# A change to a kernel

A Trainium2 kernel in raw Bass. Each change is traced through the code before it is run; then its result is given, and at the end why.

## The inputs

The reference program's inputs, by name, type and shape:

~~~text
L0_attn_x: float32 [4, 512, 128]
L0_attn_W_qkv: float32 [4, 128, 3072]
L0_attn_W_r: float32 [4, 128, 1024]
L0_attn_W_o: float32 [4, 1024, 128]
L0_attn_u: float32 [16, 64]
L0_attn_v: float32 [16, 64]
L0_attn_ln1_g: float32 [4, 128]
L0_attn_ln1_b: float32 [4, 128]
L0_attn_W_ff1: float32 [4, 128, 512]
L0_attn_b_ff1: float32 [4, 512]
L0_attn_W_ff2: float32 [4, 512, 128]
L0_attn_b_ff2: float32 [4, 128]
L0_attn_ln2_g: float32 [4, 128]
L0_attn_ln2_b: float32 [4, 128]
L0_ffn_gate_wi: float32 [128, 512]
L0_ffn_gate_bi: float32 [512]
L0_ffn_gate_wo: float32 [512, 128]
L0_ffn_gate_bo: float32 [128]
L0_ffn_exp_wi: float32 [8, 128, 512]
L0_ffn_exp_bi: float32 [8, 512]
L0_ffn_exp_wo: float32 [8, 512, 128]
L0_ffn_exp_bo: float32 [8, 128]
L0_c: float32 [4, 128]
L0_wmod: float32 [128, 768]
~~~

## The kernel

This version passes the check below. Parts that the changes do not touch are left out, as marked.

~~~python
import collections
from contextlib import ExitStack
import numpy as np
import concourse.bass as bass
from concourse import mybir
F32 = mybir.dt.float32
F32R = mybir.dt.float32r
U32 = mybir.dt.uint32
I32 = mybir.dt.int32
ALU = mybir.AluOpType
ACT = mybir.ActivationFunctionType
AX_X = mybir.AxisListType.X
P = 128
EPS = 1e-5
SELU_SCALE = 1.0507009873554805
SELU_ALPHA = 1.6732632423543772
def wait_alone(engine, signal, value):
    engine.wait_ge(signal, value)
    engine.nop(nofuse=True)
def places(fills, first_bank):
    on, found = [0, 0], {}
    for n, key in enumerate(fills):
        bank = (n + first_bank) % 2
# ... lines 24 to 26 left out
def adaln_block(nc, x_d, wqkv_d, wr_d, wo_d, u_d, uv_d, ln1g_d, ln1b_d, wf1_d, bf1_d, wf2_d, bf2_d, ln2g_d, ln2b_d,
                gwi_d, gbi_d, gwo_d, gbo_d, ew_d, ewo_d, c_d, wmod_d, rt_d, out_d):
    B, S, D = x_d.shape
    L, _, QKV = wqkv_d.shape
    HD = QKV // 3
    DH = 64
    PAIRS = HD // P
    DF = wf1_d.shape[2]
    FT = DF // P
    E, _, WW = ew_d.shape
    KT = S // P
    NT = B * KT
    STEPS = PAIRS * 2 * KT
    QS = DH ** -0.5
    HEADS = 2 * PAIRS
    STEPS = PAIRS * KT
    LAST = PAIRS - 1
    QR = 32
    MOVED = 16 * KT * KT // 2
# ... lines 46 to 49 left out
    for n, key in ((17, ("h1", 0)), (18, ("f1", 0)), (19, ("f1", 1)), (21, ("f1", 2)), (22, ("f1", 3)), (23, ("f2", 0)),
                   (25, ("h", 0)), (26, ("f2", 1))):
# ... lines 52 to 56 left out
    FIRST, FIRST_ON = places([("kr", i) for i in range(L * PAIRS)] + [("c", 0), ("k", 0), ("q", 0), ("v", 0)], 0)
    BODY, BODY_ON = places([key for keys in FILLS_AT for key in keys], len(FIRST) % 2)
    END, END_ON = places([("h1", 0)] + [("f1", f) for f in range(FT)] + [("f2", 0), ("f2", 1)], 0)
    FILLS = len(BODY)
    ITEMS = L * B
    assert FILLS % 2 == 0 and len(FIRST) % 2 == 0 and PAIRS % 2 == 0
    assert B & (B - 1) == 0 and L & (L - 1) == 0 and FT == 4
    LOG_B = B.bit_length() - 1
    GT = 2 * P
# ... lines 66 to 71 stand in the diff
    LOADS_O = 8
    ctx = ExitStack()
    with ctx:
        def sb(name, shape, dt=F32):
            return ctx.enter_context(nc.sbuf_tensor(name, shape, dt))
        def ps(name, banks=1):
            return ctx.enter_context(nc.psum_tensor(name, [P, banks * 512], F32))
        def sem(name):
            return ctx.enter_context(nc.semaphore(name))
        X = sb("X", [P, NT * D])
        H = sb("H", [P, (B + 1) * KT * D])
        HTC = sb("HTC", [P, S])
        MOD = sb("MOD", [P, B, 3 * D])
        CT = sb("CT", [P, B])
        CE = sb("CE", [P, B])
        CB = sb("CB", [P, B, P])
        WM = sb("WM", [P, 6 * D])
        WQKV = sb("WQKV", [P, QKV])
        WP = sb("WP", [P, PAIRS * D + DF + FT * D + LNP * D])
        WO = WP[:, 0:PAIRS * D].rearrange("p (a d) -> p a d", d=D)
# ... lines 92 to 95 left out
        U = sb("U", [P, PAIRS])
        ident = sb("ident", [P, P])
        QH = sb("QH", [P, 2, S], F32R)
# ... lines 99 to 107 stand in the diff
        VV = sb("VV", [P, 4, KT, P])
        PR = sb("PR", [P, 4, 2, S])
        TR = sb("TR", [P, 2, KT, 2 * KT, KT, QR])
        PT = sb("PT", [P, 2, KT, 2, KT, P])
        VEC = sb("VEC", [P, 2, S])
        F = sb("F", [P, FT, S])
        Y = sb("Y", [P, KT, D])
        Z = sb("Z", [P, KT, D])
        YT = sb("YT", [P, S])
        ST = sb("ST", [P, NT, 6])
        MV = sb("MV", [P, NT, 2])
        VE = sb("VE", [P, NT])
        RS = sb("RS", [P, NT])
        HALF = sb("HALF", [P, NT])
        MIN = sb("MIN", [P, 4, 2])
        SUM = sb("SUM", [P, 4, 2])
        RC = sb("RC", [P, 4, 2])
        tr0 = TR[:, 0].rearrange("p a b c d -> p (a b c d)")
        tr1 = TR[:, 1].rearrange("p a b c d -> p (a b c d)")
        pt0 = PT[:, 0].rearrange("p a b c d -> p (a b c d)")
        pr = PR[:, :, :, :].rearrange("p a b c -> p (a b c)")
        WR = tr0.rearrange("p (l n) -> p l n", l=L)
        RT = tr1[:, 0:S]
        KRS = PT[:, :].rearrange("p s i h k n -> p (s i h k n)").rearrange("p (l a n) -> p l a n", l=2, a=PAIRS)
# ... lines 132 to 156 stand in the diff
            flat = tr1[:, at:at + n]
            at += n
# ... lines 159 to 161 left out
        HIT, SEEN, MARK = small(2, KT * 2, E), small(2, 2 * KT + 1, E), small(KT * 2, E)
        RANK, SPOT, SPOTU, SHARE = small(KT, E), small(KT * 2), small(B, KT * 2).bitcast(U32), small(B, KT, 2)
        BASE, FIRST_BASE, COUNT, ENDS = small(E), small(E), small(E), small(E)
        STEP, EDGE, UPTO, WORK = small(THRESHOLDS), small(E, THRESHOLDS), small(E, E), small(E, E)
# ... lines 166 to 169 left out
        BEYOND, DEST = (small(GROUPS, 2).bitcast(U32) for n in range(2))
        TABLE, BEHIND = small(2, GROUPS).bitcast(I32), small(E).bitcast(I32)
        assert at <= 8 * KT * P
        TOP = sb("TOP", [P, KT, 8])
        TIX = sb("TIX", [P, KT, 8], U32)
        TIF = sb("TIF", [P, KT, 8])
        WS = sb("WS", [P, KT, 2])
        IOTA = sb("IOTA", [P, E])
        ZERO = sb("ZERO", [P, 2 * RW])
        SB = [ps(f"SB{i}", 2) for i in range(2)]
        PVB, OAC = ps("PVB"), ps("OAC")
        PJ = [ps(f"PJ{i}") for i in range(2)]
        FB = [SB[i // 2][:, i % 2 * 512:i % 2 * 512 + 512] for i in range(4)]
        ld_x, ld_c, ld_k, ld_moe, ld_ewo = (sem(n) for n in ("ld_x", "ld_c", "ld_k", "ld_moe", "ld_ewo"))
        ld_w = [sem(f"w{i}") for i in range(3)]
        ld_r = sem("ld_r")
        ld_kr = [sem(f"kr{i}") for i in range(2)]
        ld_o, ld_wo, ld_rt, ld_h = (sem(n) for n in ("ld_o", "ld_wo", "ld_rt", "ld_h"))
        ld_t = [sem(f"t{i}") for i in range(2)]
        ident_ok = sem("ident_ok")
        dve_ok = sem("dve_ok")
        var_ok, rstd_ok = sem("var_ok"), sem("rstd_ok")
        exp_c, cb_ok, mod_ok, mod_in = sem("exp_c"), sem("cb_ok"), sem("mod_ok"), sem("mod_in")
        norm_ok, tr_ok, tr_in = sem("norm_ok"), sem("tr_ok"), sem("tr_in")
        wc_ok, htc_ok, zero_ok = sem("wc_ok"), sem("htc_ok"), sem("zero_ok")
        ks_ok, kh_ok, k_ok, ql_ok = (sem(n) for n in ("ks_ok", "kh_ok", "k_ok", "ql_ok"))
# ... lines 196 to 199 left out
        fill_ok = sem("fill_ok")
        bank_in = [sem(f"bank{i}_in") for i in range(2)]
        score_ok, min_ok, exp_ok, rec_ok, prob_ok = (sem(n) for n in ("score_ok", "min_ok", "exp_ok", "rec_ok", "prob_ok"))
        turn_ok = sem("turn_ok")
        mv_in = [[sem(f"mv{i}{half}_in") for half in "ab"] for i in range(2)]
        act_ok = sem("act_ok")
        pv_ok, vec_in, o_ok, o_in = (sem(n) for n in ("pv_ok", "vec_in", "o_ok", "o_in"))
# ... lines 207 to 220 stand in the diff
            return it * FILLS + len(FIRST)
        def on_bank_before(k, it):
            return it * (FILLS // 2) + (FIRST_ON[k] + 1)
# ... lines 224 to 233 left out
        def _(sp):
# ... lines 235 to 338 left out
            sp.wait_ge(turn_ok, ITEMS * STEPS + 2)
            sp.wait_ge(pv_ok, ITEMS * PAIRS + 1)
            move(LAST)
            sp.wait_ge(ld_kr[0], 16 * (2 + ITEMS * PAIRS // 2))
# ... lines 343 to 352 stand in the diff
                         ZERO[:, 0:2 * D].unsqueeze(1).to_broadcast([P, NT * P // P, 2 * D])).then_inc(clear_out, 16)
            clear(rows_d[E * CAPACITY:, :])
            sp.wait_ge(behind_ok, 1)
            for e in range(E):
                at = sp.value_load(BEHIND[0:1, e:e + 1], min_val=0, max_val=E * CAPACITY - GT)
                clear(rows_d[bass.ds(at, GT), :])
            sp.wait_ge(table_ok, 1)
            for i in range(2):
# ... lines 361 to 372 stand in the diff
                sp.dma_start(SLOT[:, b].rearrange("p t k d -> p t (k d)"),
                             slots_d[2 * b * S:2 * (b + 1) * S, :].rearrange("(t p k) d -> p t (k d)", p=P, k=2)).then_inc(ld_s[b], 16)
# ... lines 375 to 379 left out
        def _(pool):
            nc.gpsimd.memset(ident[:, :], 0.0).then_inc(ident_ok, 1)
            pool.wait_ge(ident_ok, 1)
            nc.gpsimd.affine_select(out=ident[:, :], in_=ident[:, :], compare_op=ALU.not_equal, fill=1.0, base=0,
                                    pattern=[[-1, P]], channel_multiplier=1).then_inc(ident_ok, 1)
            nc.gpsimd.iota(IOTA[:, :], [[1, E]], base=0, channel_multiplier=0,
                           allow_small_or_imprecise_dtypes=True).then_inc(ident_ok, 1)
            nc.gpsimd.memset(ZERO[:, :], 0.0)
# ... lines 388 to 396 stand in the diff
                wait_alone(pool, bank_in[k], on_bank[k] + m)
                nc.gpsimd.tensor_tensor(KS[:, :], KS[:, :], KR[:, p % 2, :], ALU.add).then_inc(ks_ok, 1)
# ... lines 399 to 414 left out
            def affine(n, it, slot, params):
                y, z = Y[:, :, :], Z[:, :, :]
                a = LN[:, n, :].unsqueeze(1).to_broadcast([P, KT, D])
                if n == 0:
                    wait_alone(pool, ld_o, params)
                    wait_alone(pool, yn_ok, it + 1)
                    nc.gpsimd.tensor_tensor(y, y, a, ALU.mult).then_inc(ys_ok, 1)
                elif n == 1:
                    wait_alone(pool, ys_ok, it + 1)
                    nc.gpsimd.tensor_tensor(y, y, a, ALU.add).then_inc(h1_ok, 1)
                elif n == 2:
                    wait_alone(pool, zn_ok, it + 1)
                    nc.gpsimd.tensor_tensor(z, z, a, ALU.mult).then_inc(zs_ok, 1)
                elif n == 3:
                    wait_alone(pool, zs_ok, it + 1)
                    h = H[:, bass.ts(slot, S)].rearrange("p (t d) -> p t d", d=D)
                    nc.gpsimd.tensor_tensor(h, z, a, ALU.add).then_inc(h2_ok, 1)
# ... lines 432 to 436 left out
            with pool.Fori(0, ITEMS) as it:
# ... lines 438 to 443 left out
                for n in range(STEPS):
# ... lines 445 to 454 left out
                    if n in RSTD_AT:
                        rstd(it * 2 + 2 + RSTD_AT[n], KT)
                    for i in AFFINE:
# ... lines 458 to 468 stand in the diff
            pool.wait_ge(const_ok, 1)
            nc.gpsimd.affine_select(out=BEFORE, in_=ONES, compare_op=ALU.is_gt, fill=0.0, base=0,
# ... lines 471 to 487 stand in the diff
                for t in range(KT):
                    for k in range(2):
# ... lines 490 to 503 left out
        def _(act):
# ... lines 505 to 546 left out
            with act.Fori(0, ITEMS) as it:
# ... lines 548 to 550 left out
                for n in range(STEPS):
# ... lines 552 to 563 left out
                    if on_act_probs(n - 1):
                        act.wait_ge(rec_ok, steps + (n + 1))
                        for h in range(2):
                            pr = PR[:, (n - 1) % 4, h, :]
                            ins = nc.scalar.mul(pr, pr, RC[:, (n - 1) % 4, h:h + 1])
# ... lines 569 to 584 stand in the diff
                    act.wait_ge(e1_ok, j + 1)
                    act.wait_ge(eh_ok, j + 1)
                    for kind, out, signal in ((ACT.Exp, EX, ee_ok), (ACT.Relu, RL, er_ok)):
# ... lines 588 to 594 stand in the diff
                act.wait_ge(share_ok, B)
                for t in range(KT):
                    ins = nc.scalar.mul(SLOT[:, b, t, 0, :], SLOT[:, b, t, 0, :], SHARE[:, b, t, 0:1])
                ins.then_inc(part_ok, 1)
# ... lines 599 to 613 stand in the diff
                                           RS[:, t:t + 1], ALU.subtract, ALU.mult)
                link(last)
            def row(ap):
                return ap.unsqueeze(1).to_broadcast([P, KT, D])
            def tk(ap):
                return ap.rearrange("p (t d) -> p t d", d=D)
            def chain(base):
                n = [0]
                def link(ins):
                    n[0] += 1
                    ins.then_inc(dve_ok, 1)
                    if isinstance(base, int):
                        dve.wait_ge(dve_ok, base + n[0])
                    else:
                        wait_alone(dve, dve_ok, base + n[0])
                return link, n
            link, n0 = chain(0)
            dve.wait_ge(exp_c, 1)
            link(v.tensor_scalar(CE[:, :], CE[:, :], 1.0, None, ALU.add))
# ... lines 633 to 667 stand in the diff
            link(v.tensor_tensor(UV[:, 1, :], UV[:, 1, :], UV[:, 0, :], ALU.subtract))
            link(v.tensor_scalar(UV[:, 1, :], UV[:, 1, :], -QS, None, ALU.mult))
            dve.wait_ge(ld_r, 16)
            for l in range(L):
                link(v.tensor_tensor(WRV, WR[:, l, :], UV[:, 1, :], ALU.mult))
# ... lines 673 to 679 stand in the diff
            v.memset(PR[:, :, :, :].rearrange("p a b c -> p (a b c)"), 0.0)
            v.memset(SUM[:, :, :], 1.0)
# ... lines 682 to 689 left out
            for n in range(4):
                last = v.memset(ONE[32 * n:32 * n + 1, :].bitcast(F32), 1.0)
            last.then_inc(zero_ok, 1)
# ... lines 693 to 703 stand in the diff
                    link(last)
                elif n in (2, 6):
                    for t in range(KT):
                        last = v.bn_aggr(MV[:, t, :], ST[:, t, :])
                    link(last)
                    v.tensor_scalar(VE[:, 0:KT], MV[:, 0:KT, 1], EPS, None, ALU.add).then_inc(var_ok, 1)
                elif n == 0:
                    dve.wait_ge(o_ok, it + 1)
# ... lines 712 to 718 stand in the diff
                    last.then_inc((yn_ok, zn_ok)[n == 8], 1)
                elif n in (4, 7):
                    i = n == 7
                    m, k, _ = table["f2", i]
                    r = slice(2 * i, 2 * i + 2)
                    dve.wait_ge(fill_ok, fills + m)
                    v.tensor_tensor(Z[:, r, :], PJ[k][:, i * 256:i * 256 + 256].rearrange("p (t d) -> p t d", d=D),
                                    LN[:, 4, :].unsqueeze(1).to_broadcast([P, 2, D]), ALU.add).then_inc(bank_in[k], 1)
                    if i:
                        for j in range(2):
                            wait_alone(dve, bank_in[table["f2", j][1]], bank_total(table, ("f2", j)))
# ... lines 730 to 772 left out
            for n in range(STEPS - 2, STEPS):
                turn(n, (ITEMS - 1) * (STEPS - PAIRS), (ITEMS - 1) * PAIRS, (ITEMS - 1) * (PAIRS // 2 * MOVED))
            def add_branch(b):
# ... lines 776 to 810 stand in the diff
                v.tensor_scalar(e, e, 1.0, -1.0, ALU.min, ALU.add).then_inc(et_ok, 1)
            def selu(j, hidden):
# ... lines 813 to 816 left out
            def gate_tiles(b):
                for f in range(FT):
                    j = b * FT + f
                    capped(j)
                    if f >= 1:
                        selu(j - 1, HID[:, b % 2, f - 1, :])
                if b >= 2:
                    dve.wait_ge(e2_ok, b - 1)
# ... lines 825 to 838 stand in the diff
                for k in range(2):
                    last = v.tensor_tensor(hit[:, :, k, :], TIF[:, :, k:k + 1].to_broadcast([P, KT, E]),
                                           IOTA[:, :].unsqueeze(1).to_broadcast([P, KT, E]), ALU.is_equal)
                link(last)
                v.tensor_tensor(SEEN[:, b % 2, KT:2 * KT, :], hit[:, :, 0, :], hit[:, :, 1, :], ALU.add).then_inc(seen_ok, 1)
                link(v.tensor_tensor(WS[:, :, 0:1], TOP[:, :, 0:1], TOP[:, :, 1:2], ALU.add))
# ... lines 845 to 851 stand in the diff
                v.tensor_tensor(BASE, BASE, ranks[:, KT * E:(KT + 1) * E], ALU.add).then_inc(rk_in, 1)
                mark, hit = (at.rearrange("p (t k) e -> p t k e", k=2) for at in (MARK, HIT[:, b % 2]))
                for k in range(2):
                    last = v.tensor_tensor(mark[:, :, k, :], hit[:, :, k, :], RANK, ALU.mult)
# ... lines 856 to 869 stand in the diff
            link(v.tensor_tensor(EDGE, COUNT.unsqueeze(2).to_broadcast([P, E, THRESHOLDS]),
                                 STEP.unsqueeze(1).to_broadcast([P, E, THRESHOLDS]), ALU.is_gt))
# ... lines 872 to 900 left out
                    selu(B * FT + 2 * i + half, HIDG[:, i % 2, 2 * half:2 * half + 2, :].rearrange("p f n -> p (f n)"))
            def products(i):
# ... lines 903 to 910 stand in the diff
                ins.then_inc(ey_ok, 1)
            rows_turned(0)
# ... lines 913 to 920 left out
            for b in range(B):
                dve.wait_ge(part_ok, b + 1)
                for t in range(KT):
                    last = v.scalar_tensor_tensor(out=SLOT[:, b, t, 0, :], in0=SLOT[:, b, t, 1, :], scalar=SHARE[:, b, t, 1:2],
# ... lines 925 to 931 stand in the diff
            mm = nc.tensor.matmul
            def mod_rows(n):
                for b in range(B):
                    i = n * B + b
                    if i >= 2:
                        pe.wait_ge(mod_in, i - 1)
                    mm(PJ[b % 2][:, 0:3 * D], CB[:, b, :], WM[:, n * 3 * D:(n + 1) * 3 * D], start=True, stop=True
                       ).then_inc(mod_ok, 1)
            def transposes(bank, src):
                for t in range(KT):
                    last = nc.tensor.transpose(bank[:, t * P:(t + 1) * P], src[:, t * P:(t + 1) * P], ident[:, :])
                return last
# ... lines 944 to 1027 left out
            with pe.Fori(0, ITEMS) as it:
# ... lines 1029 to 1037 left out
                for n in range(STEPS):
# ... lines 1039 to 1042 left out
                    for key in FILLS_AT[n]:
# ... lines 1044 to 1060 left out
                        if key[0] == "v":
                            if p == 3:
                                pe.wait_ge(ld_wo, layers + 16)
                                pe.wait_ge(o_in, it + 2)
# ... lines 1065 to 1137 stand in the diff
                for f in range(FT):
# ... lines 1139 to 1153 stand in the diff
                    for f in range(FT):
                        last = mm(PJ[i % 2][:, h * P:(h + 1) * P], HIDG[:, i % 2, f, h * P:(h + 1) * P],
                                  weights[:, bass.ds(e * FT * D + f * D, D)], start=(f == 0), stop=(f == FT - 1))
# ... lines 1157 to 1172 left out
    B, S, D = a["L0_attn_x"].shape
    L = a["L0_attn_W_qkv"].shape[0]
    FT = a["L0_attn_b_ff1"].shape[1] // P
    E = a["L0_ffn_exp_bi"].shape[0]
# ... lines 1177 to 1201 left out
~~~

## The check

Each version is built for the chip and then run in the instruction-level simulator with its race detector on. The run must end, and the outputs must be finite and agree with the reference within bounds. A version can fail by a data race, a semaphore race, a deadlock, NaN or inf, wrong values, a read of memory that it has not written, or a refusal by the build. The simulator fills memory that was never written with NaN and refuses most reads of bytes that still belong to an earlier tile. The race detector takes semaphore waits and drains, with what follows from them, as order. Queue order serves between TensorE's matmuls and transposes, except in the row-tile case below; on another engine it does not order a compute instruction's write after an earlier compute instruction's read, whatever the distance. It also counts as data races, when nothing orders them, two engines on one PSUM bank and 32-partition quadrant, reads included; two matmuls from different row tiles of one tiling mode into one bank and quadrant; and two Pool instructions in which different Q7 cores both read or both write the same 16 partitions, the cores being counted from each operand's start partition. A wait on an engine's compute instruction covers its earlier compute instructions. Most reads of SBUF or PSUM bytes last written under another tensor's name are refused, padding included.

## Change 1, to the kernel above

~~~diff
--- before.py
+++ after.py
@@ -66,6 +66,7 @@
     CAPACITY = NT * P + GT
     GROUPS = (2 * NT * P - E) // GT + E
     RW = D + 4
+    NS = 6
     NOWHERE = 2.0 ** 17
     THRESHOLDS = NT * P // GT
     LNP = 5
@@ -99,9 +100,10 @@
         QL = sb("QL", [P, 2, S], F32R)
         KH = sb("KH", [P, 2, S], F32R)
         KL = sb("KL", [P, 2, S], F32R)
-        KR = sb("KR", [P, 2, S])
-        KS = sb("KS", [P, S])
-        QF = sb("QF", [P, S])
+        KK = sb("KK", [P, 4 * S])
+        KR = KK[:, 0:2 * S].rearrange("p (a s) -> p a s", a=2)
+        KS = KK[:, 2 * S:3 * S]
+        QF = KK[:, 3 * S:4 * S]
         ONE = sb("ONE", [P, P], F32R)
         CRP = sb("CRP", [P, 2, S], F32R)
         WC = sb("WC", [P, L, HEADS])
@@ -132,25 +134,30 @@
         UV = pr[:, 0:2 * HD].rearrange("p (a b) -> p a b", a=2)
         WRV = pr[:, 2 * HD:3 * HD]
         TERM_HIGH, TERM_LOW = (F[0:L * HEADS, n, :].bitcast(F32R) for n in range(2))
-        EWO = tr0.rearrange("p (e f d) -> p e f d", e=E, f=FT)
-        WT = pr[:, 0:4 * WW].rearrange("p (s c) -> p s c", s=4)
-        HID = PT[:, 1].rearrange("p a b c d -> p (a b c d)").rearrange("p (s f n) -> p s f n", s=2, f=FT)
-        HT = pt0[:, 0:B * S]
-        EX = pt0[:, B * S:B * S + FT * S].rearrange("p (f n) -> p f n", f=FT)
-        RL = F
-        ROW = [at[:, n:n + 2 * KT * RW].rearrange("p (t k c) -> p t k c", t=KT, k=2)
-               for at in (WQKV, WP) for n in (0, 2 * KT * RW)]
-        GR = WQKV[:, 0:8 * RW].rearrange("p (s h c) -> p s h c", s=4, h=2)
-        SLOT = HID.rearrange("p s f n -> p (s f n)").rearrange("p (b t k d) -> p b t k d", b=B, t=KT, k=2)
+        HID = tr0.rearrange("p (s f n) -> p s f n", s=2, f=FT)
+        EX = pr[:, 0:FT * S].rearrange("p (f n) -> p f n", f=FT)
+        RL = KK[:, :].rearrange("p (f n) -> p f n", f=FT)
+        MOD2 = WQKV[:, 0:B * 3 * D].rearrange("p (b n) -> p b n", b=B)
+        at = B * 3 * D
+        GWI = WQKV[:, at:at + DF]
+        GWO = WQKV[:, at + DF:at + DF + FT * D].rearrange("p (f d) -> p f d", f=FT)
+        at += DF + FT * D
+        GBO = WQKV[:, at:at + D]
+        GBI = WQKV[:, at + D:at + D + FT]
+        HT = [VV[:, 0].rearrange("p t d -> p (t d)"), VV[:, 1].rearrange("p t d -> p (t d)"), HTC[:, :],
+              VV[:, 2].rearrange("p t d -> p (t d)")]
+        YG = CB
+        EWO = pt0.rearrange("p (e f d) -> p e f d", e=E, f=FT)
+        pt1 = PT[:, 1].rearrange("p a b c d -> p (a b c d)")
+        ROW = [at.rearrange("p (t k c) -> p t k c", t=KT, k=2)
+               for at in [pt1[:, n * 2 * KT * RW:(n + 1) * 2 * KT * RW] for n in range(3)] + [WP[:, 0:2 * KT * RW]]]
+        WT = pt1[:, 0:NS * WW].rearrange("p (s c) -> p s c", s=NS)
+        GR = F[:, :, :].rearrange("p f n -> p (f n)")[:, 0:2 * NS * RW].rearrange("p (s h c) -> p s h c", s=NS, h=2)
         HIDG = HID.rearrange("p s f n -> p s (f n)")[:, :, 0:FT * GT].rearrange("p s (f n) -> p s f n", f=FT)
         XT = YT[:, :].rearrange("p (s n) -> p s n", s=2)
         OUTR = [at[:, 2 * n:2 * n + 2, :] for at in (Z, Y) for n in range(2)]
-        GWI = tr1[:, 0:DF]
-        GWO = tr1[:, DF:DF + FT * D].rearrange("p (f d) -> p f d", f=FT)
-        at = DF + FT * D
-        GBO = tr1[:, at:at + D]
-        GBI = tr1[:, at + D:at + D + FT]
-        at += D + FT
+        SLOT = tr0.rearrange("p (b t k d) -> p b t k d", b=B, t=KT, k=2)
+        at = 0
         def small(*shape):
             nonlocal at
             n = int(np.prod(shape))
@@ -207,14 +214,14 @@
         yn_ok, ys_ok, h1_ok, zn_ok, zs_ok, h2_ok = (sem(n) for n in ("yn_ok", "ys_ok", "h1_ok", "zn_ok", "zs_ok", "h2_ok"))
         e1_ok, ee_ok, er_ok, et_ok, eh_ok, e2_ok, ey_ok, fin_ok, st_out = (
             sem(n) for n in ("e1_ok", "ee_ok", "er_ok", "et_ok", "eh_ok", "e2_ok", "ey_ok", "fin_ok", "st_out"))
-        const_ok, pj_in, seen_ok, rk_ok, rk_in, mark_ok, spot_ok, share_ok = (
-            sem(n) for n in ("const_ok", "pj_in", "seen_ok", "rk_ok", "rk_in", "mark_ok", "spot_ok", "share_ok"))
+        const_ok, hx_ok, one_ok, og_in, seen_ok, rk_ok, rk_in, mark_ok, spot_ok, share_ok = (
+            sem(n) for n in ("const_ok", "hx_ok", "one_ok", "og_in", "seen_ok", "rk_ok", "rk_in", "mark_ok", "spot_ok", "share_ok"))
         table_ok, xt_ok, behind_ok, clear_out, part_ok = (
             sem(n) for n in ("table_ok", "xt_ok", "behind_ok", "clear_out", "part_ok"))
         slot_out = [sem(f"slot{i}_out") for i in range(4)]
         ld_s = [sem(f"s{i}") for i in range(B)]
         rows_out = [sem(f"rows{i}_out") for i in range(2)]
-        ld_g = [sem(f"g{i}") for i in range(4)]
+        ld_g = [sem(f"g{i}") for i in range(NS)]
         rows_d = nc.dram_tensor("expert_rows", [E * CAPACITY + GT, RW], F32).ap()
         slots_d = nc.dram_tensor("slots", [2 * NT * P, D], F32).ap()
         def fills_before(it):
@@ -343,10 +350,13 @@
             sp.wait_ge(ld_kr[1], 16 * (1 + ITEMS * PAIRS // 2))
             for i in range(2):
                 sp.wait_ge(ld_t[i], 16 * (1 + ITEMS * PAIRS // 2))
-            sp.wait_ge(o_ok, ITEMS + 1)
+            for i in range(3):
+                sp.wait_ge(ld_w[i], 16 * (L + 1))
+            sp.wait_ge(fill_ok, fills_before(ITEMS))
             for dst, src in ((GWI, gwi_d), (GWO, gwo_d.rearrange("(a p) d -> p a d", p=P)), (GBI, gbi_d),
                              (GBO, gbo_d.partition_broadcast(P))):
                 sp.dma_start(dst, src).then_inc(ld_moe, 16)
+            sp.wait_ge(pv_ok, ITEMS * PAIRS + 3)
             for e in range(E):
                 sp.dma_start(EWO[:, e], ewo_d[e].rearrange("(a p) d -> p a d", p=P)).then_inc(ld_ewo, 16)
             sp.dma_start(slots_d.rearrange("(p a h) d -> p a (h d)", p=P, h=2),
@@ -361,12 +371,12 @@
                 sp.wait_ge(rows_out[i], 16 * 2 * KT * (B // 2))
             sp.wait_ge(clear_out, 16 * (E + 2))
             for i in range(GROUPS):
-                if i >= 4:
-                    sp.wait_ge(ey_ok, i - 3)
+                if i >= NS:
+                    sp.wait_ge(ey_ok, i - NS + 1)
                 e = sp.value_load(TABLE[0:1, 0, i:i + 1], min_val=0, max_val=E - 1)
-                sp.dma_start(WT[:, i % 4, :], ew_d[bass.ds(e, 1)].rearrange("o p c -> p (o c)")).then_inc(ld_g[i % 4], 16)
+                sp.dma_start(WT[:, i % NS, :], ew_d[bass.ds(e, 1)].rearrange("o p c -> p (o c)")).then_inc(ld_g[i % NS], 16)
                 at = sp.value_load(TABLE[0:1, 1, i:i + 1], min_val=0, max_val=E * CAPACITY)
-                sp.dma_start(GR[:, i % 4], rows_d[bass.ds(at, GT), :].rearrange("(h p) c -> p h c", p=P)).then_inc(ld_g[i % 4], 16)
+                sp.dma_start(GR[:, i % NS], rows_d[bass.ds(at, GT), :].rearrange("(h p) c -> p h c", p=P)).then_inc(ld_g[i % NS], 16)
             for i in range(4):
                 sp.wait_ge(slot_out[i], 32 * ((GROUPS - 1 - i) // 4 + 1))
             for b in range(B):
@@ -388,9 +398,10 @@
             nc.gpsimd.memset(HALF[:, :], -0.5).then_inc(ident_ok, 1)
             nc.gpsimd.memset(tr1[:, S:], 0.0)
             pool.wait_ge(ident_ok, 4)
-            def rstd(n, tiles):
+            def rstd(n, tiles, first=0):
                 pool.wait_ge(var_ok, n)
-                nc.gpsimd.tensor_tensor(RS[:, 0:tiles], VE[:, 0:tiles], HALF[:, 0:tiles], ALU.pow).then_inc(rstd_ok, 1)
+                r = slice(first, first + tiles)
+                nc.gpsimd.tensor_tensor(RS[:, r], VE[:, r], HALF[:, r], ALU.pow).then_inc(rstd_ok, 1)
             def sum_k(p, pairs, loads, table, on_bank):
                 _, k, m = table["k", p]
                 wait_alone(pool, ld_kr[p % 2], loads + (p // 2 + 1) * 16)
@@ -458,11 +469,24 @@
                         if AFFINE[i] == n:
                             affine(i, it, slot, params)
             probs(STEPS - 1, (ITEMS - 1) * STEPS)
-            rstd(2 * L * B + 2, KT)
+            def row(b, i):
+                return MOD2[:, b, i * D:(i + 1) * D].unsqueeze(1).to_broadcast([P, KT, D])
+            rstd(2 * L * B + 2, NT - KT, KT)
+            pool.wait_ge(rstd_ok, 2 * L * B + 2)
+            for t in range(NT - KT):
+                last = nc.gpsimd.tensor_scalar(H[:, t * D:(t + 1) * D], X[:, t * D:(t + 1) * D], MV[:, KT + t, 0:1],
+                                               RS[:, KT + t:KT + t + 1], ALU.subtract, ALU.mult)
+            last.then_inc(hx_ok, 1)
+            pool.wait_ge(one_ok, 1)
+            pool.wait_ge(hx_ok, 1)
+            hs = [H[:, b * S:(b + 1) * S].rearrange("p (t d) -> p t d", d=D) for b in range(B)]
+            for b in range(B - 1):
+                nc.gpsimd.tensor_tensor(hs[b], hs[b], row(b, 1), ALU.mult).then_inc(hx_ok, 1)
+            for b in range(B - 1):
+                pool.wait_ge(hx_ok, b + 2)
+                nc.gpsimd.tensor_tensor(hs[b], hs[b], row(b, 0), ALU.add).then_inc(norm_ok, 1)
+            rstd(2 * L * B + 3, KT)
             for i in range(2):
-                affine(i, ITEMS, B - 1, (L + 1) * (16 * LOADS_O))
-            rstd(2 * L * B + 3, KT)
-            for i in range(2, 4):
                 affine(i, ITEMS, B - 1, (L + 1) * (16 * LOADS_O))
             pool.wait_ge(o_ok, ITEMS + 1)
             nc.gpsimd.memset(ONES, 1.0).then_inc(const_ok, 1)
@@ -471,17 +495,20 @@
                                     pattern=[[1, P]], channel_multiplier=-1).then_inc(const_ok, 1)
             nc.gpsimd.iota(NTH, [[1, GROUPS]], base=0, channel_multiplier=0, allow_small_or_imprecise_dtypes=True)
             nc.gpsimd.iota(PLACE, [[P, 2]], base=0, channel_multiplier=1, allow_small_or_imprecise_dtypes=True).then_inc(const_ok, 1)
-            rstd(2 * L * B + 4, NT)
-            for i in range(3):
-                pool.wait_ge(ld_w[i], 16 * (L + 1))
-            for b in range(B):
+            def copies(b):
                 pool.wait_ge(norm_ok, B + b + 1)
                 nc.gpsimd.memset(ROW[b][:, :, :, D + 1:], 0.0)
-                h = H[:, b * S:(b + 1) * S].rearrange("p (t d) -> p t d", d=D)
                 for k in range(2):
-                    nc.gpsimd.tensor_copy(ROW[b][:, :, k, 0:D], h)
+                    nc.gpsimd.tensor_copy(ROW[b][:, :, k, 0:D], hs[b])
                 nc.gpsimd.iota(ROW[b][:, :, :, D].bitcast(U32), [[2 * P, KT], [1, 2]], base=2 * b * S, channel_multiplier=2
                                ).then_inc(mark_ok, 1)
+            for b in range(B - 1):
+                copies(b)
+            rstd(2 * L * B + 4, KT)
+            for i in range(2, 4):
+                affine(i, ITEMS, B - 1, (L + 1) * (16 * LOADS_O))
+            rstd(2 * L * B + 5, KT)
+            copies(B - 1)
             for b in range(B):
                 pool.wait_ge(mark_ok, b + 1)
                 pool.wait_ge(spot_ok, b + 1)
@@ -569,16 +596,26 @@
                         ins.then_inc(act_ok, 1)
             for p in range(PAIRS, PAIRS + 3):
                 take_vec(p - 3, (ITEMS - 1) * PAIRS)
+            def gate_tiles(b):
+                for f in range(FT):
+                    j = b * FT + f
+                    act.wait_ge(e1_ok, j + 1)
+                    act.wait_ge(eh_ok, j + 1)
+                    nc.scalar.activation(EX[:, j % 4, :], FB[j % 4], ACT.Exp, bias=GBI[:, f:f + 1]).then_inc(ee_ok, 1)
+                    nc.scalar.activation(RL[:, j % 4, :], FB[j % 4], ACT.Relu, bias=GBI[:, f:f + 1]).then_inc(er_ok, 1)
+            act.wait_ge(ld_moe, 16 * 4)
+            act.wait_ge(turn_ok, ITEMS * STEPS)
+            for i in range(2):
+                act.wait_ge(ld_kr[i], 16 * (2 - i + ITEMS * PAIRS // 2))
+            act.wait_ge(ks_ok, ITEMS * PAIRS + 1)
+            act.wait_ge(k_ok, ITEMS * PAIRS + 1)
+            act.wait_ge(ql_ok, ITEMS * PAIRS + 1)
+            gate_tiles(0)
             for key in END:
                 if on_act(key):
                     take_fill(key, END, fills_before(ITEMS), 0)
-            act.wait_ge(ld_moe, 16 * 4)
-            for j in range(B * FT):
-                b, f = divmod(j, FT)
-                act.wait_ge(e1_ok, j + 1)
-                act.wait_ge(eh_ok, j + 1)
-                nc.scalar.activation(EX[:, j % 4, :], FB[j % 4], ACT.Exp, bias=GBI[:, f:f + 1]).then_inc(ee_ok, 1)
-                nc.scalar.activation(RL[:, j % 4, :], FB[j % 4], ACT.Relu, bias=GBI[:, f:f + 1]).then_inc(er_ok, 1)
+            for b in range(1, B):
+                gate_tiles(b)
             for i in range(GROUPS):
                 for half in range(2):
                     j = B * FT + 2 * i + half
@@ -588,7 +625,7 @@
                         for c in range(2):
                             cols = slice(c * GT, (c + 1) * GT)
                             ins = nc.scalar.activation(out[:, j % 4, cols], FB[j % 4][:, cols], kind,
-                                                       bias=WT[:, i % 4, DF + 2 * half + c:DF + 2 * half + c + 1])
+                                                       bias=WT[:, i % NS, DF + 2 * half + c:DF + 2 * half + c + 1])
                         ins.then_inc(signal, 1)
             for b in range(B):
                 act.wait_ge(ld_s[b], 16)
@@ -599,15 +636,14 @@
         @block.vector
         def _(dve):
             v = nc.vector
-            def norm_stats(src, tiles, link, n):
+            def norm_stats(src, tiles, link, first=0):
                 for t in range(tiles):
-                    last = v.bn_stats(ST[:, t, :], src[:, t * D:(t + 1) * D])
+                    last = v.bn_stats(ST[:, first + t, :], src[:, t * D:(t + 1) * D])
                 link(last)
                 for t in range(tiles):
-                    last = v.bn_aggr(MV[:, t, :], ST[:, t, :])
+                    last = v.bn_aggr(MV[:, first + t, :], ST[:, first + t, :])
                 link(last)
-                v.tensor_scalar(VE[:, 0:tiles], MV[:, 0:tiles, 1], EPS, None, ALU.add).then_inc(var_ok, 1)
-                wait_alone(dve, rstd_ok, n)
+                v.tensor_scalar(VE[:, first:first + tiles], MV[:, first:first + tiles, 1], EPS, None, ALU.add).then_inc(var_ok, 1)
             def normalise(dst, src, tiles, link):
                 for t in range(tiles):
                     last = v.tensor_scalar(dst[:, t * D:(t + 1) * D], src[:, t * D:(t + 1) * D], MV[:, t, 0:1],
@@ -633,35 +669,34 @@
             link(v.reciprocal(CE[:, :], CE[:, :]))
             link(v.tensor_tensor(CE[:, :], CE[:, :], CT[:, :], ALU.mult))
             v.tensor_copy(CB[:, :, :], CE[:, :].unsqueeze(2).to_broadcast([P, B, P])).then_inc(cb_ok, 1)
-            def take_mod(n):
+            def take_mod(n, mod):
                 for b in range(B):
                     dve.wait_ge(mod_ok, n * B + b + 1)
-                    last = v.tensor_copy(MOD[:, b, :], PJ[b % 2][:, 0:3 * D])
+                    last = v.tensor_copy(mod[:, b, :], PJ[b % 2][:, 0:3 * D])
                     last.then_inc(mod_in, 1)
                 dve.wait_ge(mod_in, (n + 1) * B)
-            def modulated(n, link):
-                norm_stats(X, NT, link, n)
-                normalise(H, X, NT, link)
-                for b in range(B):
+            def modulated(batches, n, mod, link):
+                tiles = KT * len(batches)
+                at = batches[0] * S
+                norm_stats(X[:, at:], tiles, link)
+                wait_alone(dve, rstd_ok, n)
+                normalise(H[:, at:], X[:, at:], tiles, link)
+                for b in batches:
                     h = tk(H[:, b * S:(b + 1) * S])
-                    last = v.scalar_tensor_tensor(out=h, in0=row(MOD[:, b, D:2 * D]), scalar=1.0, in1=h,
+                    last = v.scalar_tensor_tensor(out=h, in0=row(mod[:, b, D:2 * D]), scalar=0.0 if mod is MOD2 else 1.0, in1=h,
                                                   op0=ALU.add, op1=ALU.mult)
                 link(last)
-                for b in range(B):
+                for b in batches:
                     h = tk(H[:, b * S:(b + 1) * S])
-                    v.tensor_tensor(h, h, row(MOD[:, b, 0:D]), ALU.add).then_inc(norm_ok, 1)
-            def take_transposed():
-                for b in range(B):
-                    dve.wait_ge(tr_ok, b + 2)
-                    v.tensor_copy(HT[:, b * S:(b + 1) * S], (PVB, OAC)[b % 2][:, :]).then_inc(tr_in, 1)
-            def signed_gate(link):
-                g = MOD[:, :, 2 * D:3 * D]
+                    v.tensor_tensor(h, h, row(mod[:, b, 0:D]), ALU.add).then_inc(norm_ok, 1)
+            def signed_gate(mod, link):
+                g = mod[:, :, 2 * D:3 * D]
                 a, s = tk(Y[:, :, :].rearrange("p a b -> p (a b)")), tk(Z[:, :, :].rearrange("p a b -> p (a b)"))
                 link(v.scalar_tensor_tensor(out=a, in0=g, scalar=-1.0, in1=g, op0=ALU.mult, op1=ALU.max))
                 link(v.tensor_scalar(a, a, 0.25, None, ALU.max))
                 link(v.tensor_scalar(s, g, 0.0, 2.0, ALU.is_ge, ALU.mult))
                 link(v.scalar_tensor_tensor(out=g, in0=s, scalar=-1.0, in1=a, op0=ALU.add, op1=ALU.mult))
-            take_mod(0)
+            take_mod(0, MOD)
             dve.sem_inc(bank_in[0], 1)
             dve.sem_inc(bank_in[1], 1)
             dve.wait_ge(ld_k, 32)
@@ -673,7 +708,7 @@
                 link(v.tensor_reduce(WC[:, l, :], WRV.rearrange("p (h e) -> p h e", e=DH), AX_X, ALU.add))
             v.tensor_copy(UV[:, 0, 0:1], UV[:, 1, 0:1]).then_inc(wc_ok, 1)
             dve.wait_ge(ld_x, 16)
-            modulated(1, link)
+            modulated(range(B), 1, MOD, link)
             dve.wait_ge(tr_ok, 1)
             v.tensor_copy(HTC[:, :], PVB[:, :]).then_inc(htc_ok, 1)
             v.memset(H[:, B * S:(B + 1) * S], 0.0)
@@ -693,11 +728,11 @@
             dve.wait_ge(zero_ok, 2)
             for signal, n in ((exp_ok, 4), (mv_in[0][0], MOVED), (mv_in[0][1], MOVED), (act_ok, 1), (pv_ok, 1), (o_in, 1), (h2_ok, 1)):
                 dve.sem_inc(signal, n)
-            signed_gate(link)
+            signed_gate(MOD, link)
             before = n0[0]
             LINKS = 4
             y, z = Y[:, :, :].rearrange("p a b -> p (a b)"), Z[:, :, :].rearrange("p a b -> p (a b)")
-            def finish(n, it, slot, link, table, fills):
+            def finish(n, it, slot, link, table, fills, norms=0):
                 if n in (1, 5):
                     for t in range(KT):
                         last = v.bn_stats(ST[:, t, :], (y, z)[n == 5][:, t * D:(t + 1) * D])
@@ -712,7 +747,7 @@
                     v.tensor_tensor(y, OAC[:, :], H[:, bass.ts(slot, S)], ALU.add).then_inc(o_in, 1)
                     wait_alone(dve, o_in, it + 2)
                 elif n in (3, 8):
-                    wait_alone(dve, rstd_ok, it * 2 + (2 if n == 3 else 3))
+                    wait_alone(dve, rstd_ok, it * 2 + (2 if n == 3 else 3) + norms)
                     for t in range(KT):
                         part = (y, z)[n == 8][:, t * D:(t + 1) * D]
                         last = v.tensor_scalar(part, part, MV[:, t, 0:1], RS[:, t:t + 1], ALU.subtract, ALU.mult)
@@ -776,35 +811,30 @@
                 x, branch = tk(X[:, b * S:(b + 1) * S]), tk(H[:, b * S:(b + 1) * S])
                 link(v.tensor_tensor(branch, branch, row(MOD[:, b, 2 * D:3 * D]), ALU.mult))
                 return v.tensor_tensor(x, x, branch, ALU.add)
-            link, n1 = chain(ITEMS * LINKS + before)
-            for b in range(B - 1):
-                add_branch(b)
-            end = (ITEMS + 1) * LINKS + before + B - 1
+            link, n2 = chain(ITEMS * LINKS + before)
             def bank_total(table, key):
                 return on_bank_before(table[key][1], ITEMS) + table[key][2]
-            for n in (0, 1, 2, 3, 4, 7, 5, 6, 8):
-                finish(n, ITEMS, B - 1, link, END, fills_before(ITEMS))
-            wait_alone(dve, h2_ok, ITEMS + 2)
-            link, n2 = chain(end)
-            dve.wait_ge(dve_ok, end)
-            link(add_branch(B - 1))
-            take_mod(1)
-            modulated(2 * L * B + 4, link)
-            take_transposed()
-            dve.wait_ge(tr_in, B)
-            signed_gate(link)
-            dve.wait_ge(ld_moe, 16 * 4)
-            dve.wait_ge(ident_ok, 4)
-            dve.wait_ge(const_ok, 3)
+            def finish_last(*pieces):
+                for n in pieces:
+                    finish(n, ITEMS, B - 1, link, END, fills_before(ITEMS), 1)
+            def take_transposed(b):
+                dve.wait_ge(tr_ok, b + 2)
+                v.tensor_copy(HT[b], PVB[:, :]).then_inc(tr_in, 1)
+            for i in range(3):
+                dve.wait_ge(ld_w[i], 16 * (L + 1))
+            dve.wait_ge(fill_ok, fills_before(ITEMS))
+            for b in range(B - 1):
+                last = add_branch(b)
+            link(last)
+            norm_stats(X, NT - KT, link, KT)
+            take_mod(1, MOD2)
+            one = MOD2[:, :, D:2 * D]
+            v.tensor_scalar(one, one, 1.0, None, ALU.add).then_inc(one_ok, 1)
+            signed_gate(MOD2, link)
+            finish_last(0, 1, 2, 3)
             for signal, n in ((er_ok, 4), (eh_ok, 4)):
                 dve.sem_inc(signal, n)
-            v.tensor_scalar(STEP, IOTA[:, 0:THRESHOLDS], float(GT), None, ALU.mult)
-            v.tensor_scalar(FIRST_BASE, IOTA[:, :], float(CAPACITY), -NOWHERE, ALU.mult, ALU.add)
-            v.tensor_scalar(BASE, IOTA[:, :], float(CAPACITY), -NOWHERE, ALU.mult, ALU.add)
-            v.memset(SEEN.rearrange("p a b c -> p (a b c)"), 0.0)
-            link(v.tensor_tensor(UPTO, IOTA[:, :].unsqueeze(2).to_broadcast([P, E, E]),
-                                 IOTA[:, :].unsqueeze(1).to_broadcast([P, E, E]), ALU.is_ge))
-            y = Y[:, :, :]
+            y = tk(YG[:, :, :].rearrange("p a b -> p (a b)"))
             def capped(j):
                 dve.wait_ge(ee_ok, j + 1)
                 e = EX[:, j % 4, :]
@@ -825,14 +855,14 @@
                 selu(b * FT + FT - 1, HID[:, b % 2, FT - 1, :])
             def best_two(b):
                 dve.wait_ge(e2_ok, b + 1)
-                v.scalar_tensor_tensor(out=y, in0=tk(PJ[b % 2][:, :]), scalar=SELU_SCALE, in1=row(GBO),
-                                       op0=ALU.mult, op1=ALU.add).then_inc(pj_in, 1)
-                wait_alone(dve, pj_in, b + 1)
+                v.scalar_tensor_tensor(out=y, in0=tk(OAC[:, :]), scalar=SELU_SCALE, in1=row(GBO),
+                                       op0=ALU.mult, op1=ALU.add).then_inc(og_in, 1)
+                wait_alone(dve, og_in, b + 1)
                 for t in range(KT):
-                    last = v.max(TOP[:, t, :], Y[:, t, :])
+                    last = v.max(TOP[:, t, :], y[:, t, :])
                 link(last)
                 for t in range(KT):
-                    last = v.max_index(TIX[:, t, :], TOP[:, t, :], Y[:, t, :])
+                    last = v.max_index(TIX[:, t, :], TOP[:, t, :], y[:, t, :])
                 link(last)
                 link(v.tensor_copy(TIF[:, :, :], TIX[:, :, :]))
                 hit = HIT[:, b % 2].rearrange("p (t k) e -> p t k e", k=2)
@@ -845,7 +875,7 @@
                 link(v.reciprocal(WS[:, :, 1:2], WS[:, :, 0:1]))
                 v.tensor_tensor(SHARE[:, b], TOP[:, :, 0:2], WS[:, :, 1:2].to_broadcast([P, KT, 2]), ALU.mult).then_inc(share_ok, 1)
             def positions(b):
-                ranks = (PVB, OAC)[b % 2]
+                ranks = PVB
                 dve.wait_ge(rk_ok, b + 1)
                 link(v.tensor_tensor(RANK, ranks[:, 0:KT * E].rearrange("p (t e) -> p t e", e=E),
                                      BASE.unsqueeze(1).to_broadcast([P, KT, E]), ALU.add))
@@ -856,14 +886,38 @@
                 link(last)
                 link(v.tensor_reduce(SPOT, MARK, AX_X, ALU.add))
                 v.tensor_scalar(SPOTU[:, b, :], SPOT, NOWHERE, None, ALU.add).then_inc(spot_ok, 1)
+            dve.wait_ge(ld_moe, 16 * 4)
+            for half in range(2):
+                dve.wait_ge(mv_in[0][half], (ITEMS * PAIRS // 2 + 1) * MOVED)
+            for b in range(B - 1):
+                take_transposed(b)
             gate_tiles(0)
-            for b in range(B):
-                if b + 1 < B:
-                    gate_tiles(b + 1)
-                if b >= 1:
-                    positions(b - 1)
-                best_two(b)
-            positions(B - 1)
+            finish_last(4, 7, 5, 6)
+            gate_tiles(1)
+            finish_last(8)
+            for half in range(2):
+                dve.wait_ge(mv_in[1][half], (ITEMS * PAIRS // 2 + 1) * MOVED)
+            dve.wait_ge(const_ok, 3)
+            v.tensor_scalar(STEP, IOTA[:, 0:THRESHOLDS], float(GT), None, ALU.mult)
+            v.tensor_scalar(FIRST_BASE, IOTA[:, :], float(CAPACITY), -NOWHERE, ALU.mult, ALU.add)
+            v.tensor_scalar(BASE, IOTA[:, :], float(CAPACITY), -NOWHERE, ALU.mult, ALU.add)
+            v.memset(SEEN.rearrange("p a b c -> p (a b c)"), 0.0)
+            link(v.tensor_tensor(UPTO, IOTA[:, :].unsqueeze(2).to_broadcast([P, E, E]),
+                                 IOTA[:, :].unsqueeze(1).to_broadcast([P, E, E]), ALU.is_ge))
+            best_two(0)
+            wait_alone(dve, h2_ok, ITEMS + 2)
+            link(add_branch(B - 1))
+            modulated([B - 1], 2 * L * B + 5, MOD2, link)
+            gate_tiles(2)
+            positions(0)
+            best_two(1)
+            take_transposed(B - 1)
+            positions(1)
+            gate_tiles(3)
+            best_two(2)
+            positions(2)
+            best_two(3)
+            positions(3)
             dve.wait_ge(rk_in, B)
             v.tensor_scalar(BEHIND, BASE, NOWHERE, None, ALU.add).then_inc(behind_ok, 1)
             link(v.tensor_tensor(COUNT, BASE, FIRST_BASE, ALU.subtract))
@@ -903,8 +957,8 @@
                 if i >= 4:
                     dve.wait_ge(slot_out[i % 4], 32 * (i // 4))
                 dve.wait_ge(e2_ok, B + i + 1)
-                bias = WT[:, i % 4, DF + FT:]
-                v.tensor_tensor(DEST[:, i, :], GR[:, i % 4, :, D].bitcast(U32), BEYOND[:, i, :], ALU.bitwise_or)
+                bias = WT[:, i % NS, DF + FT:]
+                v.tensor_tensor(DEST[:, i, :], GR[:, i % NS, :, D].bitcast(U32), BEYOND[:, i, :], ALU.bitwise_or)
                 ins = v.scalar_tensor_tensor(out=OUTR[i % 4], in0=PJ[i % 2][:, 0:GT].rearrange("p (h d) -> p h d", d=D),
                                              scalar=SELU_SCALE, in1=bias.unsqueeze(1).to_broadcast([P, 2, D]),
                                              op0=ALU.mult, op1=ALU.add)
@@ -925,7 +979,7 @@
                                                   in1=SLOT[:, b, t, 0, :], op0=ALU.mult, op1=ALU.add)
                 link(last)
                 part, x = SLOT[:, b, :, 0, :], tk(X[:, b * S:(b + 1) * S])
-                link(v.tensor_tensor(part, part, row(MOD[:, b, 2 * D:3 * D]), ALU.mult))
+                link(v.tensor_tensor(part, part, row(MOD2[:, b, 2 * D:3 * D]), ALU.mult))
                 v.tensor_tensor(x, x, part, ALU.add).then_inc(fin_ok, 1)
         @block.tensor
         def _(pe):
@@ -1065,73 +1119,87 @@
                             output(p - 3, pairs)
             last_item = (ITEMS - 1) * PAIRS
             output(LAST - 2, last_item)
+            for k in range(2):
+                pe.wait_ge(bank_in[k], on_bank_before(k, ITEMS))
+            mod_rows(1)
             for p in (LAST - 1, LAST):
                 for half in range(2):
                     values(p, half, last_item, (ITEMS - 1) * (PAIRS // 2 * MOVED))
                 output(p, last_item)
-            on_bank = [on_bank_before(k, ITEMS) for k in range(2)]
-            pe.wait_ge(ld_o, (L + 1) * 16 * LOADS_O)
-            for key in END:
-                if key[0] == "h1":
-                    pe.wait_ge(h1_ok, ITEMS + 1)
-                if key == ("f1", 0):
-                    _, j, c = END["h1", 0]
-                    pe.wait_ge(bank_in[j], on_bank[j] + c)
-                part(key, END, fills_before(ITEMS), on_bank)
-            for k in range(2):
-                pe.wait_ge(bank_in[k], on_bank_before(k, ITEMS) + END_ON[k])
-            mod_rows(1)
-            for b in range(B):
+            def second_transposes(b):
                 pe.wait_ge(norm_ok, B + b + 1)
-                if b >= 2:
-                    pe.wait_ge(tr_in, b - 1)
-                transposes((PVB, OAC)[b % 2], H[:, b * S:(b + 1) * S]).then_inc(tr_ok, 1)
-            pe.wait_ge(tr_in, B)
-            pe.wait_ge(ld_moe, 16 * 4)
-            pe.wait_ge(const_ok, 3)
+                if b == B - 1:
+                    pe.wait_ge(rk_in, b - 1)
+                pe.wait_ge(tr_in, b)
+                transposes(PVB, H[:, b * S:(b + 1) * S]).then_inc(tr_ok, 1)
             def gate_hidden(b):
+                pe.wait_ge(ld_moe, 16 * 4)
+                pe.wait_ge(tr_in, b + 1)
                 for f in range(FT):
                     j = b * FT + f
                     pe.wait_ge(er_ok, j + 1)
-                    mm(FB[j % 4], GWI[:, f * P:(f + 1) * P], HT[:, b * S:(b + 1) * S], start=True, stop=True).then_inc(e1_ok, 1)
+                    mm(FB[j % 4], GWI[:, f * P:(f + 1) * P], HT[b], start=True, stop=True).then_inc(e1_ok, 1)
             def gate_second(b):
                 pe.wait_ge(eh_ok, (b + 1) * FT + 4)
-                if b >= 2:
-                    pe.wait_ge(pj_in, b - 1)
+                pe.wait_ge(o_in, ITEMS + 2)
+                if b >= 1:
+                    pe.wait_ge(og_in, b)
                 for q in range(KT):
                     for f in range(FT):
-                        last = mm(PJ[b % 2][:, q * P:(q + 1) * P], HID[:, b % 2, f, q * P:(q + 1) * P], GWO[:, f, :],
+                        last = mm(OAC[:, q * P:(q + 1) * P], HID[:, b % 2, f, q * P:(q + 1) * P], GWO[:, f, :],
                                   start=(f == 0), stop=(f == FT - 1))
                 last.then_inc(e2_ok, 1)
             def ranks(b):
-                bank = (PVB, OAC)[b % 2]
+                bank = PVB
+                pe.wait_ge(const_ok, 3)
                 pe.wait_ge(seen_ok, b + 1)
-                if b >= 2:
-                    pe.wait_ge(rk_in, b - 1)
+                pe.wait_ge(tr_in, B - 1 if b < B - 2 else B)
+                if b >= 1:
+                    pe.wait_ge(rk_in, b)
                 seen = SEEN[:, b % 2].rearrange("p t e -> p (t e)")
                 for back in range(KT + 1):
                     at = (KT - back) * E
                     last = mm(bank[:, 0:(KT + 1) * E], BEFORE if back == 0 else ONES, seen[:, at:at + (KT + 1) * E],
                               start=(back == 0), stop=(back == KT))
                 last.then_inc(rk_ok, 1)
+            on_bank = [on_bank_before(k, ITEMS) for k in range(2)]
+            def end_part(key):
+                if key[0] == "h1":
+                    pe.wait_ge(mod_in, 2 * B)
+                    pe.wait_ge(ld_o, (L + 1) * 16 * LOADS_O)
+                    pe.wait_ge(h1_ok, ITEMS + 1)
+                if key == ("f1", 0):
+                    _, j, c = END["h1", 0]
+                    pe.wait_ge(bank_in[j], on_bank[j] + c)
+                part(key, END, fills_before(ITEMS), on_bank)
+            for b in range(B - 1):
+                second_transposes(b)
             gate_hidden(0)
+            for key in END:
+                end_part(key)
             gate_hidden(1)
             gate_second(0)
-            for b in range(B):
-                if b + 2 < B:
-                    gate_hidden(b + 2)
-                ranks(b)
-                if b + 1 < B:
-                    gate_second(b + 1)
+            ranks(0)
+            gate_hidden(2)
+            gate_second(1)
+            ranks(1)
+            second_transposes(B - 1)
+            gate_second(2)
+            gate_hidden(3)
+            ranks(2)
+            gate_second(3)
+            ranks(3)
             def turned(i):
                 bank = (PVB, OAC)[i % 2]
-                pe.wait_ge(ld_g[i % 4], (i // 4 + 1) * 32)
-                if i < 2:
-                    pe.wait_ge(rk_in, B - 1 + i)
+                pe.wait_ge(ld_g[i % NS], (i // NS + 1) * 32)
+                if i == 0:
+                    pe.wait_ge(rk_in, B)
+                elif i == 1:
+                    pe.wait_ge(og_in, B)
                 else:
                     pe.wait_ge(xt_ok, i - 1)
                 for h in range(2):
-                    last = nc.tensor.transpose(bank[:, h * P:(h + 1) * P], GR[:, i % 4, h, 0:D], ident[:, :])
+                    last = nc.tensor.transpose(bank[:, h * P:(h + 1) * P], GR[:, i % NS, h, 0:D], ident[:, :])
                 last.then_inc(tr_ok, 1)
             def hidden(i):
                 pe.wait_ge(xt_ok, i + 1)
@@ -1139,15 +1207,16 @@
                     j = B * FT + 2 * i + f // 2
                     if f % 2 == 0:
                         pe.wait_ge(er_ok, j + 1)
-                    ins = mm(FB[j % 4][:, f % 2 * GT:(f % 2 + 1) * GT], WT[:, i % 4, f * P:(f + 1) * P],
+                    ins = mm(FB[j % 4][:, f % 2 * GT:(f % 2 + 1) * GT], WT[:, i % NS, f * P:(f + 1) * P],
                              XT[:, i % 2, :], start=True, stop=True)
                     if f % 2:
                         ins.then_inc(e1_ok, 1)
             def second(i):
                 e = pe.value_load(TABLE[0:1, 0, i:i + 1], min_val=0, max_val=E - 1)
                 pe.wait_ge(eh_ok, B * FT + 2 * (i + 1) + 4)
-                pe.wait_ge(pj_in, min(B + i - 1, B))
-                if i >= 2:
+                if i < 2:
+                    pe.wait_ge(bank_in[i], on_bank_before(i, ITEMS) + END_ON[i])
+                else:
                     pe.wait_ge(ey_ok, i - 1)
                 weights = EWO.rearrange("p e f d -> p (e f d)")
                 for h in range(2):
~~~

### Trace

**Step 1. The hunks in order.**
- NS=6 group slots; KR, KS and QF become views of one tensor KK.
- Aliases move: HID to TR[:,0], EX to PR, RL to KK, MOD2 and the gate weights to WQKV, HT to VV and HTC, YG to CB, EWO to PT[:,0], ROW and WT to PT[:,1] and WP, GR to F; `small` starts at 0 of TR[:,1].
- New semaphores hx_ok, one_ok, og_in; pj_in goes; ld_g has NS entries.
- SP: gate loads wait on ld_w and fill_ok, EWO on pv_ok; groups go modulo NS.
- Pool: `rstd` gets a first tile; Pool normalises batches 0 to 2; `copies` is split around affine 2 and 3.
- ACT: gate_tiles(0) before END, the rest after.
- DVE: batched `modulated`, `take_transposed(b)` through PVB, a new tail order.
- PE: mod_rows(1) earlier; second transposes, gates and ranks interleaved; ranks only in PVB, gate output only in OAC.

**Step 2. Sizes.** `transposes` takes 128-column tiles of H, so D=128, with S=512, KT=4, FT=4; the tail names batches 0 to 3, and HT has four entries, so B=4. The WQKV aliases need 1536+512+512+128+4 = 2692 columns; QKV is 384·PAIRS. Fills at n=26 need PAIRS·4 > 26 with PAIRS even, so PAIRS is at least 8 and 3072 columns are there. In PT[:,1] (4096), three ROWs take 3·1056 = 3168 and WT takes 6·644 = 3864. GR takes 12·132 = 1584 of F's 2048. All fit.

**Step 3. var_ok and rstd_ok.** The first norm gives 1 and the items 2·ITEMS. The new norm of batches 0 to 2 gives 2LB+2, which `rstd(2 * L * B + 2, NT - KT, KT)` awaits. finish(2) gives +3, finish(6) +4, the last `modulated` +5. finish(3) waits for it·2+2+1 with it=ITEMS, which is +3, and finish(8) for +4. The counts match.

**Step 4. norm_ok has increments from two engines. Can they change places?** Pool adds three (B+1 to B+3) and DVE one. DVE's comes after its wait on rstd_ok 2LB+5; Pool issues that `rstd` after `copies(2)` has waited for B+3. The increments are ordered.

**Step 5. EX over PR.** ACT waits for turn_ok ITEMS·STEPS, while SP waits for two more. EX covers pr[0:2048], which is PR slots 0 and 1. The two turns after the loop are steps STEPS-2 and STEPS-1, and STEPS is a multiple of 4, so they read slots 2 and 3. The smaller count is enough.

**Step 6. RL over KK.** ACT waits on ld_kr, ks_ok, k_ok and ql_ok. The ld_kr values equal SP's own final waits. The lines that increment k_ok and ql_ok are left out, so those two counts are not established here.

**Step 7. `y` is rebound to the CB view while `finish` closes over it. Does a later piece read it?** Pieces 0, 1 and 3 use `y` and run in `finish_last(0, 1, 2, 3)`, before the rebinding. Pieces 5 and 8 pick `z` from the tuple, and 4 and 7 write Z directly in the printed lines. What follows line 729 is left out. LINKS=4 is used up by pieces 1, 2, 5 and 6, so no further linked operation fits in piece 7.

**Step 8. Beginning of the tail.** DVE adds branches and takes mod_rows(1). PE has waited on bank_in for both PJ banks before it, and i=4 to 7 wait for mod_in 3 to 6, which DVE supplies. HT[0] to HT[2] overwrite VV and HTC only after tr_ok, which PE increments after values(LAST) and after its bank_in waits. tr_ok stands at 1 from the first transpose; second_transposes(0 to 2) bring it to 4, and take_transposed(0 to 2) wait for 2, 3, 4 and bring tr_in to 3.

PE's gate_hidden(0) needs er_ok 1 to 4, covered by DVE's increment of 4. ACT's gate_tiles(0) needs eh_ok 1 to 4, likewise covered. END follows on PE and ACT, feeding finish(4, 7). gate_second(0) needs eh_ok 8, reached by gate_tiles(0), and o_in ITEMS+2, reached by finish(0). This stretch advances.

**Step 9. Middle of the tail, the two queues side by side.**

DVE: best_two(0), add_branch(3), modulated([3]), gate_tiles(2), positions(0), best_two(1), take_transposed(3), positions(1).

PE: gate_second(0), ranks(0), gate_hidden(2), gate_second(1), ranks(1), second_transposes(3), gate_second(2).

- ranks(0): seen_ok 1 from best_two(0), tr_in 3. Runs, rk_ok=1.
- gate_hidden(2): tr_in 3. Runs.
- modulated([3]): h2_ok ITEMS+2 from Pool's affine(3), then rstd +5. Runs; norm_ok=B+4.
- positions(0): rk_ok 1. Runs, and `.then_inc(rk_in, 1)` makes rk_in=1.
- gate_second(1): eh_ok 12, og_in 1. Runs.
- best_two(1): e2_ok 2. Runs, seen_ok=2.
- ranks(1): seen_ok 2, rk_in 1. Runs, rk_ok=2.

**Step 10. Is second_transposes(3) able to start?** Its lines are `if b == B - 1:` and `pe.wait_ge(rk_in, b - 1)`, so with b=3 it waits for rk_in ≥ 2. The second increment of rk_in is in positions(1). On DVE that stands after take_transposed(3), whose line is `dve.wait_ge(tr_ok, b + 2)`, that is tr_ok ≥ 5. tr_ok is 4, and the fifth increment is exactly the one on second_transposes(3). The next increments, in `turned`, are behind it on PE's queue.

So DVE waits for PE's transpose, and PE waits for DVE's positions(1).

**Step 11. Could another increment of rk_in break the ring?** The printed increment is one per `positions`, on the BASE update. After four of them, DVE's `dve.wait_ge(rk_in, B)` guards the read of BASE, and ranks(b) waits for rk_in ≥ b as "previous positions done". Both imply a count from 0. No printed sem_inc touches rk_in. The engines are independent processors that meet only through semaphores, as the Trainium skill's big-picture page states, and neither queue can pass its blocked wait. The protective intent is clear: PVB must not be overwritten before positions(1) has read the ranks of batch 1. The DVE order contradicts it.

**Step 12. Remaining places.** Group slots: SP waits for ey_ok i-5 from i=6, and `turned` waits for (i//6+1)·32 on ld_g[i%6]; two 16s per group match. second(0) and second(1) wait on bank_in totals after END, so PJ is free. YG over CB: CB's last readers are the matmuls of mod_rows(1), long before e2_ok. WT over ROW: SP waits on rows_out first.

**Step 13. Weighing.** The ring between second_transposes(B-1) and take_transposed(B-1) is met on every schedule, since both waits are in fixed queue order. Nothing printed before it shows a race or bad read; the unseen k_ok and ql_ok counts are only a small uncertainty, and a wrong excess there would also stall. The forecast is a deadlock, with PE at rk_in ≥ 2 and DVE at tr_ok ≥ 5.

Verdict before the run: it deadlocks (chance of passing: 3 in 100).

### Result

The version deadlocked.

~~~text
DeadlockException: Deadlock detected!
simulate(): machine quiescent with 14 timeline(s) still parked — deadlock:
  Core 0: PE waits for DVE, DVE waits for PE.
  The program has branches, so an instruction said to be still to come may never run.
  Core 0: PE is stuck at I-6263 (EventSemaphore, just before kernel.py:996): rk_in (Sem178) is 1 and must be >= 2. DVE I-4511 (TensorTensor, kernel.py:882) would add 1, but comes 2 instructions after I-4507, where DVE is stuck; 2 more instructions would add to it.
  Core 0: DVE is stuck at I-4507 (TensorCopy, kernel.py:822): tr_ok (Sem126) is 4 an
~~~

## Trying a fix

Step 10 found it. PE is stuck at rk_in 1, needing 2, in `second_transposes(B - 1)`; DVE's adding TensorTensor (line 882), in `positions(1)`, stands behind its stuck TensorCopy (line 822), `take_transposed(B - 1)`, with tr_ok at 4. The message is cut there. The two DVE calls must change places, since PE's wait protects PVB.

~~~diff
--- before.py
+++ after.py
@@ -912,6 +912,6 @@
             positions(0)
             best_two(1)
+            positions(1)
             take_transposed(B - 1)
-            positions(1)
             gate_tiles(3)
             best_two(2)
~~~

`positions(1)` needs rk_ok 2, which `ranks(1)` gives before the transposes; it brings rk_in to 2. The transposes then bring tr_ok to 5, and the copy brings tr_in to 4 for `gate_hidden(3)` and `ranks(2)`. No count changes, and PVB passes from reader to writer in PE's order. The risk is a second fault in the group phase or in the many moved aliases, which this deadlock may have hidden; most of their printed waits hold. Chance of passing: 77 in 100.

The patched version passed the check.

The run confirms the new order through every group; it was not run on a chip. The patch cures the ring and gives up no overlap that could have happened. "The two DVE calls must change places" is too strong: on PE, `second_transposes(B - 1)` could precede `ranks(1)`, waiting for rk_in ≥ 1, if `ranks(1)` then waited for tr_in ≥ B. That needs more lines and was not run.

## Why change 1 failed

The rule comes from the code: a wait must be met by an increment that no queue holds behind the wait's own consequences. Before the change, PE issued all four second transposes, and waited for tr_in ≥ B, ahead of any `ranks`, so none of those four transposes waited on rk_in. The Trainium skill's architecture page gives each engine its own instruction stream, synchronised only by semaphores, so a chip would hang likewise (not run).

The trace in hindsight. Step 10 decided it, and step 11 closed the escape. Steps 8 and 9 also hold, since the run got as far as that pair of waits. Step 5 takes what each `turn` reads and counts from left-out lines; step 6 left the k_ok and ql_ok counts open and step 7 the rest of `finish`. The failing run stops before it could settle values or later groups; the patched version's pass answers these doubts only as far as the check reaches.

To carry over. When calls are reordered around a buffer that serves several results, here a PSUM bank for transposes and ranks, write the two engines' new call orders side by side and, for each guard on reuse of the bank, confirm that the call which raises its semaphore stands before the other engine's wait on the guarded result.
